# A change to a kernel

A Trainium2 kernel in raw Bass. Each change is traced through the code before it is run; then its result is given, and at the end why.

## The inputs

From the reference program:

~~~python
kernel_name = 'mk_conv_attn_hybrid_d2_conv_nhwc512_r4_d98976'
~~~

The reference program's inputs, by name, type and shape:

~~~text
x: float32 [16, 32, 32, 128]
L0_conv_qkv_w: float32 [384, 128]
L0_conv_q_bias: float32 [128]
L0_conv_v_bias: float32 [128]
L0_conv_logit_scale: float32 [16, 1, 1]
L0_conv_cpb_w1: float32 [128, 2]
L0_conv_cpb_b1: float32 [128]
L0_conv_cpb_w2: float32 [16, 128]
L0_conv_proj_w: float32 [128, 128]
L0_conv_proj_b: float32 [128]
L0_conv_norm1_g: float32 [128]
L0_conv_norm1_b: float32 [128]
L0_conv_fc1_w: float32 [512, 128]
L0_conv_fc1_b: float32 [512]
L0_conv_fc2_w: float32 [128, 512]
L0_conv_fc2_b: float32 [128]
L0_conv_norm2_g: float32 [128]
L0_conv_norm2_b: float32 [128]
L1_attn_Wqkv: float32 [128, 384]
L1_attn_Wout: float32 [128, 128]
L1_attn_bout: float32 [128]
L1_attn_conv_w: float32 [33, 1, 2, 16]
L1_ffn_gate_w: float32 [8, 128]
L1_ffn_gate_b: float32 [8]
L1_ffn_sw1: float32 [2, 512, 128]
L1_ffn_sb1: float32 [2, 512]
L1_ffn_sw2: float32 [2, 128, 512]
L1_ffn_sb2: float32 [2, 128]
L1_ffn_rw1: float32 [8, 512, 128]
L1_ffn_rb1: float32 [8, 512]
L1_ffn_rw2: float32 [8, 128, 512]
L1_ffn_rb2: float32 [8, 128]
~~~

## The kernel

This version passes the check below. Parts that the changes do not touch are left out, as marked.

~~~python
from contextlib import ExitStack
import math
import numpy as np
import concourse.bass as bass
from concourse import mybir
F32 = mybir.dt.float32
F16 = mybir.dt.float16
ALU = mybir.AluOpType
ACT = mybir.ActivationFunctionType
X = mybir.AxisListType.X
C = 128
P = 128
HW = 32
WS, SS = 8, 4
N = WS * WS
T = HW * HW
NP = T // P
NH, HD = 16, 8
# ... lines 19 to 32 left out
    def __init__(self, sem, per, by=1):
        self.sem, self.per, self.by = sem, per, by
    def at(self, turn, n):
        return turn * (self.per * self.by) + n * self.by
def window_constants():
# ... lines 38 to 42 left out
    ch, rr, cc = np.meshgrid(np.arange(2), np.arange(WS), np.arange(4), indexing="ij")
    y, x = rr.reshape(-1), (4 * ch + cc).reshape(-1)
    img = np.zeros((HW, HW), np.float32)
# ... lines 46 to 53 left out
    for kind in range(4):
        wy, half = (3 if kind >= 2 else 0), kind % 2
        for i in range(4):
            keys[:, i, kind, i, :] = -1.0
        for w in range(2):
# ... lines 59 to 61 left out
            if len(regions) > 1:
                for r, value in enumerate(regions):
                    queries[:, kind, :, 4 + 4 * w + r] = 10.0 * np.tile(m == value, 2)[:, None]
                    keys[:, 4 + 4 * w + r, kind, 2 * w:2 * w + 2, :] = 10.0 * (m == value)
    return rel, queries.reshape(P, 4, P), keys.reshape(P, 4, 4, N), y, x
def build(nc, NB, A, out):
    _, _, _, KY, KX = window_constants()
    with ExitStack() as ctx:
# ... lines 70 to 84 left out
        psum = ctx.enter_context(nc.psum_tensor("psum", [P, 8 * 512], F32))
# ... lines 86 to 89 left out
        def bank(i):
            return banks(i, 1)
        ident = sb("ident", [P, P])
        ident16 = sb("ident16", [P, P], F16)
# ... lines 94 to 107 left out
        ones16 = sb("ones16", [P, P], F16)
# ... lines 109 to 117 left out
        def phase_setup(c1, W):
            with ExitStack() as c2:
# ... lines 120 to 124 left out
                wqkT = keep("wqkT", [P, 3 * C])
# ... lines 126 to 131 left out
                qb2 = keep("qb2", [64, 2 * C], F16)
# ... lines 133 to 136 left out
                mx2 = keep("mx2", [P, 4, P], F16)
                selk = keep("selk", [P, 4, 4, N], F16)
                rpbx = keep("rpbx", [P, NH // 2, N])
# ... lines 140 to 170 left out
                with nc.Block() as block:
# ... lines 172 to 198 left out
                    def _(ac):
                        ac.wait_ge(s_ve, 1)
                        ac.activation(ls[:], ls[:], ACT.Exp).then_inc(s_ac, 1)
                        ac.wait_ge(s_pe, 1)
                        ac.activation(relh[:].rearrange("q a b -> q (a b)"), bank(0)[:, 0:225], ACT.Relu,
                                      bias=cpb1[:, 0:1]).then_inc(s_ac, 1)
# ... lines 205 to 209 left out
                        ac.activation(wvc[:], bank(3)[:, 0:C], ACT.Copy).then_inc(s_ac, 1)
# ... lines 211 to 217 left out
                    def _(ve):
# ... lines 219 to 223 left out
                        ve.tensor_tensor(projb[:], projb[:], bank(5)[:, 0:C], ALU.add).then_inc(s_ve, 1)
# ... lines 225 to 273 left out
        def phase_attention(c1, W):
# ... lines 275 to 278 left out
            wqkT, projT, g1, be1, qb2, pb2, msk, eps, mx2, selk, rpbx, vd = (
                W[k] for k in "wqkT projT g1 be1 qb2 pb2 msk eps mx2 selk rpbx vd".split())
            xw = sb("xw", [P, NP, C])
            xT = sb("xT", [P, 2, 4, 2, N])
            qk = sb("qk", [P, 2, 2, 2, C])
            sq = sb("sq", [P, 4 * C])
# ... lines 285 to 287 left out
            qm = sb("qm", [P, 2, 2, 2, 2, 2, N])
            mT = sb("mT", [P, 2, P], F16)
            pT = sb("pT", [P, 2, 4, 2, 2 * N])
            rs = sb("rs", [P, NH])
            on = sb("on", [P, 2, C])
            onT = sb("onT", [P, 2, P])
            h1 = sb("h1", [P, 2, C])
            st = sb("st", [P, 4, 6])
            mv = sb("mv", [P, 4, 2])
            rstd = sb("rstd", [P, 4])
# ... lines 298 to 315 stand in the diff
                    if isinstance(b, int):
                        b, p = b + p // NP, p % NP
                    else:
                        b, p = (b + p // NP if p // NP else b), p % NP
                    self.b, self.p = b, p
                    self.u, self.odd = p // 2, p % 2
                def real(self):
                    return not isinstance(self.b, int) or 0 <= self.b < NB
# ... lines 324 to 327 left out
                def kind(self):
                    return (2 if self.p >= 6 else 0) + self.odd
            def met(eng, s, q, n=1):
                if q.real():
                    eng.wait_ge(s.sem, (s.per * s.by) * NP * q.b + s.by * (s.per * q.p + n))
# ... lines 333 to 339 stand in the diff
            def written(eng, q):
                if q.real():
# ... lines 342 to 359 stand in the diff
                def _(sp):
                    def load(q):
                        if q.real():
                            met(sp, xb_ok, q - 8)
                            apart(sp)
                            unit(sp, xT_ps, q - 8)
                            apart(sp)
                            for q0, n, src in pieces(q, A["x"]):
                                sp.dma_start(xw[q0:q0 + n, q.p, :], src).then_inc(x_in[q.p].sem, 16)
# ... lines 369 to 375 stand in the diff
                            apart(sp)
                            for q0, n, dst in pieces(q, x1d):
                                sp.dma_start(dst, x1[q0:q0 + n, q.p, :]).then_inc(stored[q.p].sem, 16)
                    beats(sp, beat)
                    for p in range(NP):
                        written(sp, Pair(NB - 1, p))
# ... lines 382 to 387 stand in the diff
                            met(gp, mv_ok, q)
                            apart(gp)
                            gp.tensor_tensor(rstd[:, k:k + 1], mv[:, k, 1:2], eps[:, 0:1], ALU.add).then_inc(ve_ok.sem, 1)
# ... lines 391 to 406 stand in the diff
                    def value_rows(q):
                        if q.real():
                            met(ac, v_ps, q)
                            met(ac, o_ps, q - 8)
                            for k in range(2):
                                half = slice(64 * k, 64 * k + 64)
                                src = bank(5)[half, 256:512].rearrange("p (w h k d) -> p w h k d", w=2, k=2, d=HD)
                                i = ac.activation(vd[half, q.u, 2 * q.odd:2 * q.odd + 2, :, k, 0:HD], src[:, :, :, k, :], ACT.Copy)
                            i.then_inc(v_ok.sem, 1)
                    def masked(q, g):
                        if q.real():
                            ac.activation(qm[:, q.u % 2, :, g % 2, :, g // 2, :],
# ... lines 419 to 424 stand in the diff
                                met(ac, t_ps, q - 3)
                                ac.activation(kT[:, q.u % 2].rearrange("p a t -> p (a t)"), bank(4)[:, 2 * P:4 * P], ACT.Copy)\
                                    .then_inc(kT_ok.sem, 1)
                            masked(q, 0)
                            masked(q, 1)
# ... lines 430 to 439 stand in the diff
                            met(ac, pj_ps, q - 2)
                            ac.activation(onT[:, q.odd, :], bank(6)[:, 0:P], ACT.Copy).then_inc(onT_ok.sem, 1)
# ... lines 442 to 473 stand in the diff
                    C1, C2, ONE = 0.703952253, 2.38924456, 1.0 + 3.2e-7
                    def beat(s):
                        q = s - 2
                        if q.real():
                            met(ve, o_ps, q)
                            ve.reciprocal(rs[:], heads_out[:, :, HD]).then_inc(rs_ok.sem, 1)
                            met(ve, rs_ok, q)
                            met(ve, onT_ps, q - 2)
                            ve.tensor_tensor(on[:, q.odd, :].rearrange("p (h d) -> p h d", d=HD), heads_out[:, :, 0:HD],
                                             rs[:].unsqueeze(2).to_broadcast([P, NH, HD]), ALU.mult).then_inc(on_ok.sem, 1)
                        q = s + 1
                        if q.real():
                            met(ve, s_ps, q)
# ... lines 487 to 505 stand in the diff
                        y0, t = rsq[:, 0, :], rsq[:, 1, :]
                        q = s + 4
                        if not s.odd and q.real():
                            unit(ve, sq_ok, q)
                            ve.tensor_reduce(nrm[:], sq[:].rearrange("q (h d) -> q h d", d=HD), X, ALU.add)\
                                .then_inc(ss_ok.sem, 1)
                            unit(ve, ss_ok, q)
                            done(q, ve.tensor_scalar(nrm[:], nrm[:], 1e-24, None, ALU.max), 1)
                            done(q, ve.tensor_scalar(y0.bitcast(I32), nrm[:].bitcast(I32), -0.5, float(0x5F1FFFF9),
                                                     ALU.mult, ALU.add), 2)
                            done(q, ve.tensor_tensor(t, y0, y0, ALU.mult), 3)
                            done(q, ve.scalar_tensor_tensor(out=t, in0=t, scalar=-1.0, in1=nrm[:], op0=ALU.mult, op1=ALU.mult), 4)
                        q = s + 3
                        if s.odd and q.real():
# ... lines 520 to 523 left out
                            done(q, ve.scalar_tensor_tensor(out=y0, in0=t, scalar=1.5 * C1 * ONE, in1=y0, op0=ALU.add,
                                                            op1=ALU.mult), 8)
                            q3 = qk[:, q.u % 2].rearrange("p a k (h d) -> p (a k h) d", d=HD)
                            ve.tensor_tensor(q3, q3, y0.unsqueeze(2).to_broadcast([P, 4 * NH, HD]), ALU.mult)\
                                .then_inc(qn_ok.sem, 1)
                        q = s - 2
                        if q.real():
                            k = q.p % 4
                            y = bank(6)[:, P:2 * P]
                            met(ve, pj_ps, q)
                            ve.bn_stats(st[:, k, :], y).then_inc(st_ok.sem, 1)
                            met(ve, st_ok, q)
# ... lines 536 to 541 stand in the diff
                @block.tensor
                def _(pe):
                    high = lambda a: a.bitcast(BF16).rearrange("p (n two) -> p n two", two=2)[:, :, 1]
                    def rows(j):
                        return slice(32 * j, 32 * j + 32)
                    def half(w):
                        return slice(64 * w, 64 * w + 64)
# ... lines 549 to 555 stand in the diff
                                for j in range(4):
                                    i = pe.matmul(bank(j)[:, 64 * (2 * w + k):64 * (2 * w + k) + 64],
                                                  high(qm[rows(j), q.u % 2, q.odd, k, w].rearrange("p g t -> p (g t)")),
                                                  high(kT[rows(j), q.u % 2, q.odd, half(w)]), start=True, stop=True)
                        i.then_inc(s_ps.sem, 1)
                    def turned_scores(q):
                        met(pe, mx_ok, q + 1)
                        met(pe, mT_ok, q)
                        for w in range(2):
                            for k in range(2):
                                for j in range(4):
                                    pe.matmul(bank(j)[half(k), 256 + P * w:256 + P * w + P], selk[rows(j), q.kind(), 2 * w + k, :],
                                              mT[rows(j), q.odd, :], start=(w == 0), stop=False, skip_group_check=True)
# ... lines 569 to 572 left out
                                                  kT[rows(j), q.u % 2, q.odd, half(w)],
                                                  qm[rows(j), q.u % 2, q.odd, k, w].rearrange("p g t -> p (g t)"),
                                                  start=False, stop=(w == 1), skip_group_check=True)
# ... lines 576 to 584 stand in the diff
                                    h = 2 * j + g
                                    i = pe.matmul(bank(7)[half(w), 2 * (HD + 1) * h:2 * (HD + 1) * (h + 1)],
                                                  pT[:, q.odd, j, w, N * g:N * g + N],
                                                  vd[:, q.u, 2 * q.odd + w, h].rearrange("p k d -> p (k d)"), start=True, stop=True)
                        i.then_inc(o_ps.sem, 1)
                    def value_rows(q):
                        if q.real():
                            unit(pe, xT_ok, q)
                            met(pe, v_ok, q - 1)
                            for w in range(2):
                                i = pe.matmul(bank(5)[:, 256 + C * w:256 + C * w + C],
                                              xT[:, q.u % 2, 2 * q.odd + w].rearrange("p r t -> p (r t)"), wqkT[:, 2 * C:3 * C],
                                              start=True, stop=True)
                            i.then_inc(v_ps.sem, 1)
# ... lines 599 to 641 stand in the diff
                            pe.matmul(bank(6)[:, P:2 * P], onT[:, q.odd, :], projT[:], start=True, stop=False)
                            pe.matmul(bank(6)[:, P:2 * P], ones16[0:64, :], pb2[:], start=False, stop=True)\
                                .then_inc(pj_ps.sem, 1)
# ... lines 645 to 663 stand in the diff
            assert NB % 2 == 0
            with ExitStack() as c1:
                def sb(name, shape, dt=F32):
# ... lines 667 to 669 left out
                xh = sb("f_xh", [P, 2, 4 * P], F16)
                xl = sb("f_xl", [P, 2, 4 * P], F16)
# ... lines 672 to 675 left out
                rstd = sb("f_rstd", [P, 4])
                x_in = [signal(f"f_x_in{k}", 1, 16) for k in range(4)]
                stored = [signal(f"f_stored{k}", 1, 16) for k in range(4)]
                tr_ps, hi_ok, lo_ok, ve_ok, rstd_ok, xb_ok = (
                    signal("f_" + k, 1) for k in "tr_ps hi_ok lo_ok ve_ok rstd_ok xb_ok".split())
                h_ps, gl_ok, o_ps, st_ok, mv_ok, g_ok, x_ok = (
# ... lines 682 to 686 left out
                    def real(self):
                        return not isinstance(self.g, int) or 0 <= self.g < TURNS
# ... lines 689 to 695 left out
                def met(eng, s, q, n=1):
                    if q.real():
                        eng.wait_ge(s.sem, (s.per * s.by * 4) * q.g + s.by * (s.per * q.k + n))
                def chunk(eng, s, q, f):
                    met(eng, s, q + f // FC, f % FC + 1)
                def landed(eng, q):
                    if q.real():
                        eng.wait_ge(x_in[q.k].sem, 16 * (q.g + 1))
                def groups(eng, body):
# ... lines 705 to 711 stand in the diff
                        body(Group(TURNS - 1, k))
                    body(Group(TURNS, 0))
                with nc.Block() as block:
                    @block.sync
                    def _(sp):
                        def load(q):
                            if q.real():
                                p = q - 4
                                if p.real():
                                    sp.wait_ge(stored[p.k].sem, 16 * (p.g + 1))
                                    apart(sp)
                                sp.dma_start(xm[:, q.k], q.rows(x1d)).then_inc(x_in[q.k].sem, 16)
# ... lines 724 to 732 left out
                        for k in range(4):
                            sp.wait_ge(stored[k].sem, 16 * TURNS)
                    @block.gpsimd
                    def _(gp):
                        def group(s):
                            if s.real():
# ... lines 739 to 741 left out
                                gp.tensor_tensor(xm[:, s.k], xm[:, s.k], be2[:].unsqueeze(1).to_broadcast([P, 4, C]), ALU.add)\
                                    .then_inc(xb_ok.sem, 1)
                            q = s - 1
                            if q.real():
                                met(gp, mv_ok, q, 4)
                                apart(gp)
                                gp.tensor_tensor(rstd[:], mv[:, :, 1], eps[:, 0:4], ALU.add).then_inc(ve_ok.sem, 1)
                                met(gp, ve_ok, q)
                                apart(gp)
                                gp.tensor_tensor(rstd[:], rstd[:], nhalf[:, 0:4], ALU.pow).then_inc(rstd_ok.sem, 1)
                        groups(gp, group)
                    @block.scalar
                    def _(ac):
                        def group(s):
                            for f in range(FC):
# ... lines 757 to 762 left out
                                if f == 1 and q.real():
                                    met(ac, tr_ps, q)
                                    met(ac, h_ps, q - 2, 4)
                                    ac.activation(xh[:, q.r, :], bank(q.r), ACT.Copy).then_inc(hi_ok.sem, 1)
                        groups(ac, group)
                    @block.vector
                    def _(ve):
                        def group(s):
                            q = s - 1
                            def tile_stats(t):
                                y = bank(4 + q.r)[:, C * t:C * t + C]
                                ve.bn_stats(st[:, t, :], y).then_inc(st_ok.sem, 1)
                            def tile_spread(t):
                                met(ve, st_ok, q, t + 1)
                                apart(ve)
                                ve.bn_aggr(mv[:, t, :], st[:, t, :]).then_inc(mv_ok.sem, 1)
# ... lines 779 to 806 left out
                    def _(pe):
                        def turn(q):
                            if q.real():
# ... lines 810 to 813 left out
                                i.then_inc(tr_ps.sem, 1)
# ... lines 815 to 826 left out
                        def output(q, f):
                            if q.real():
# ... lines 829 to 836 left out
                                i.then_inc(o_ps.sem, 1)
# ... lines 838 to 844 left out
        def phase_landmarks(lnT, klA, xA, xTA, yA, stR, stC):
            assert NB % 2 == 0
            TURNS = NB // 2
            with ExitStack() as c1:
# ... lines 849 to 853 left out
                rstd = sb("l_rstd", [P, NP])
# ... lines 855 to 870 left out
                st_ok, mv_ok, xn_ok = (signal("l_" + k, NP) for k in ("st_ok", "mv_ok", "xn_ok"))
                var_ok, rstd_ok, lnT_ok, kl_ps, s2_ps, d2_ok, e2_ok, m2_ok, x_ok, xT_ps, xT_ok, xkeep_ok = (
                    signal("l_" + k, 1) for k in ("var_ok rstd_ok lnT_ok kl_ps s2_ps d2_ok e2_ok m2_ok x_ok xT_ps xT_ok "
                                                  "xkeep_ok").split())
                lt_ps, lt_ok, kT_ps, kT_ok, v_ps, v_ok, bar_ok, r2_ok = (
# ... lines 876 to 885 left out
                    def real(self):
                        return not isinstance(self.g, int) or 0 <= self.g < TURNS
# ... lines 888 to 893 left out
                def met(eng, s, q, n=1):
                    if q.real():
                        eng.wait_ge(s.sem, (s.per * s.by * 8) * q.g + s.by * (s.per * q.k + n))
                def known(eng, s, q, n=1):
                    if q.real():
                        eng.wait_ge(s.sem, (s.per * s.by * 2) * q.g + s.by * (s.per * q.odd + n))
                def steps(eng, body):
# ... lines 901 to 907 stand in the diff
                        body(Step(TURNS - 1, k))
                def stages(j):
                    x = j + 6
                    return x, x - 4, x + 4, x.h
                with nc.Block() as block:
# ... lines 913 to 919 stand in the diff
                    @block.gpsimd
                    def _(gp):
                        def step(j):
# ... lines 923 to 930 left out
                            if stage == 2 and z.real():
                                known(gp, var_ok, z)
                                gp.tensor_tensor(rstd[:], rstd[:], nhalf[:, 0:NP], ALU.pow).then_inc(rstd_ok.sem, 1)
                        steps(gp, step)
                    @block.scalar
                    def _(ac):
                        def step(j):
# ... lines 938 to 949 left out
                            if stage == 0 and y.real():
                                known(ac, d2_ok, y)
                                ac.activation(e2[:], e2[:], ACT.Exp).then_inc(e2_ok.sem, 1)
                            if stage == 0 and x.real():
                                known(ac, lnT_ok, x - 4)
                                known(ac, v_ps, x - 4, 2)
                                for u in range(2):
                                    known(ac, lt_ps, x, u + 1)
                                    ac.activation(lt[:, 512 * u:512 * u + 512], bank(7), ACT.Copy).then_inc(lt_ok.sem, 1)
                            if stage in (1, 2) and x.real():
# ... lines 960 to 962 left out
                                ac.activation(kT[x.odd][:, 512 * u:512 * u + 512], bank(7), ACT.Copy).then_inc(kT_ok.sem, 1)
                            if stage == 1 and y.real():
                                known(ac, xT_ps, y)
                                ac.activation(xTA[:, y.image(), :], bank(7)[0:LM, :], ACT.Copy).then_inc(xT_ok.sem, 1)
                        steps(ac, step)
                    @block.vector
                    def _(ve):
                        def step(j):
# ... lines 971 to 997 left out
                            def value_rows(u):
                                known(ve, v_ps, x, u + 1)
                                ve.tensor_copy(v[x.odd][:, 4 * u:4 * u + 4, :].rearrange("p t c -> p (t c)"), bank(7))\
                                    .then_inc(v_ok.sem, 1)
# ... lines 1002 to 1008 left out
                            if stage == 0 and y.real():
                                known(ve, e2_ok, y)
                                ve.tensor_reduce(r2[:], e2[:], X, ALU.add).then_inc(r2_ok.sem, 1)
# ... lines 1012 to 1027 left out
                            if stage == 2 and z.real():
                                known(ve, t_land, z)
                                for t in range(NP):
                                    ve.bn_stats(st[:, t, :], t_in[:, t, :]).then_inc(st_ok.sem, 1)
                                for t in range(NP):
                                    known(ve, st_ok, z, t + 1)
                                    apart(ve)
                                    ve.bn_aggr(mv[:, t, :], st[:, t, :]).then_inc(mv_ok.sem, 1)
                                known(ve, mv_ok, z, NP)
                                ve.tensor_scalar(rstd[:], mv[:, :, 1], 1e-5, None, ALU.add).then_inc(var_ok.sem, 1)
# ... lines 1038 to 1051 left out
                    def _(pe):
                        def step(j):
# ... lines 1054 to 1062 left out
                            def values(u):
# ... lines 1064 to 1066 left out
                                i.then_inc(v_ps.sem, 1)
# ... lines 1068 to 1109 left out
                            if stage == 1 and y.real():
# ... lines 1111 to 1116 left out
                                i.then_inc(xT_ps.sem, 1)
# ... lines 1118 to 1135 left out
        def phase_pinv(xA, xTA, yA, zA, stR, stC):
            G = min(4, NB)
            with ExitStack() as c1:
# ... lines 1139 to 1159 left out
                z_ok = signal("p_z_ok", G)
                GROUPS = NB // G
                first = lambda g: isinstance(g, int) and g == 0
                last = lambda g: isinstance(g, int) and g == GROUPS - 1
# ... lines 1164 to 1170 stand in the diff
                def slot(n, i):
                    return (n % 2) * 4 + i
                with nc.Block() as block:
                    @block.sync
# ... lines 1175 to 1187 left out
                    def _(ac):
                        def bring(g):
                            for i in range(G):
                                if not first(g):
                                    ac.wait_ge(prod.sem, prod.at(g - 1, i + 1))
                                ac.activation(xts[:, i, :], xTA[:, g * G + i, :], ACT.Copy).then_inc(xt_in.sem, 1)
# ... lines 1194 to 1199 left out
                    def _(ve):
# ... lines 1201 to 1218 left out
                        def group(g):
                            def ident_minus(i, k, n):
                                ps = bank(slot(n, i))[:, 0:4 * (LM + AD)].rearrange("p (h j) -> p h j", h=4)[:, :, 0:LM]
                                eye = i64[:, k, :].unsqueeze(1).to_broadcast([P, 4, LM])
                                if k == 2:
                                    ve.scalar_tensor_tensor(out=tm[:, i], in0=ps, scalar=-0.25, in1=eye, op0=ALU.mult,
                                                            op1=ALU.add).then_inc(t_ok.sem, 1)
# ... lines 1226 to 1254 left out
                    def _(pe):
                        pe.wait_ge(s_m, 2)
                        pe.transpose(bank(0)[0:1, 0:P], mxs[:, 0:1], ident[:])
                        pe.transpose(bank(0)[0:1, P:P + LM], mxs[0:LM, 1:2], ident[0:LM, 0:LM]).then_inc(s_mt, 1)
# ... lines 1259 to 1301 left out
        def phase_mix(lnT, klA, zA, posA, wts):
            assert NB % 2 == 0
            TURNS = NB // 2
            with ExitStack() as c1:
# ... lines 1306 to 1319 left out
                on = sb("m_on", [P, 2, C])
# ... lines 1321 to 1325 left out
                rstd = sb("m_rstd", [P, NP])
# ... lines 1327 to 1356 left out
                lt_in, klm_ok, tb_ok, var_ok, rstd_ok, keep_ok, lo_ok, lg_ps, ex_ok, cwT_ps, b_ps, r_out = (
# ... lines 1358 to 1361 left out
                mv_ok, xn_ok = signal("m_mv_ok", NP), signal("m_xn_ok", NP)
# ... lines 1363 to 1367 left out
                s_ps, mx_ok, d_ok, e_ok, eT_ps, eT_ok, o_ps, r_ok, on_ok, onT_ps, onT_ok, w_ps, t2_ok, st_ok = (
# ... lines 1369 to 1376 left out
                    def real(self):
                        return not isinstance(self.g, int) or 0 <= self.g < TURNS
# ... lines 1379 to 1384 left out
                def met(eng, s, q):
                    if q.real():
                        eng.wait_ge(s.sem, (s.by * 16) * q.g + s.by * (q.k + 1))
                def known(eng, s, q, n=1):
                    if q.real():
                        eng.wait_ge(s.sem, (s.per * s.by * 2) * q.g + s.by * (s.per * q.odd + n))
                def tiles(eng, body):
# ... lines 1392 to 1398 stand in the diff
                        body(Tile(TURNS - 1, k))
                    for k in range(2 * NP):
                        body(Tile(TURNS, k))
                LOADS = ((tri, "tri"), (bout, "bout"), (b2r, "b2r"), (b2s, "b2s"), (tri16, "tri16"),
                         (ebase, "ebase"), (rconst, "rconst"), (rid16, "rid16"))
                with nc.Block() as block:
                    @block.sync
                    def _(sp):
# ... lines 1407 to 1423 left out
                        sp.wait_ge(stored.sem, stored.at(NB, 0))
                    @block.gpsimd
                    def _(gp):
# ... lines 1427 to 1438 left out
                        def step(j):
                            x, y, w = j + NP, j - NP, j - 2 * NP
                            if j.t == 0 and y.real():
                                known(gp, var_ok, y)
                                gp.tensor_tensor(rstd[:], rstd[:], nhalf[:, 0:NP], ALU.pow).then_inc(rstd_ok.sem, 1)
# ... lines 1444 to 1460 left out
                            if j.t == 3 and x.real():
                                known(gp, t_land, x)
                                gp.tensor_tensor(t_in[x.odd][:], t_in[x.odd][:], bout[:].unsqueeze(1).to_broadcast([P, NP, C]),
                                                 ALU.add).then_inc(tb_ok.sem, 1)
# ... lines 1465 to 1489 left out
                        for k in range(2):
                            gp.wait_ge(sent[k].sem, sent[k].at(TURNS, 0))
                    @block.scalar
                    def _(ac):
                        def step(j):
# ... lines 1495 to 1501 left out
                            if q.real():
                                met(ac, onT_ps, q)
                                met(ac, w_ps, q - 2)
                                ac.activation(onT[:, q.r, :], bank(0)[:, 0:P], ACT.Copy).then_inc(onT_ok.sem, 1)
                            q = j + 1
                            if q.real():
                                met(ac, d_ok, q)
                                ac.activation(e1[:, q.r], e1[:, q.r], ACT.Exp).then_inc(e_ok.sem, 1)
# ... lines 1510 to 1514 left out
                            if j.t == 1 and x.real():
                                met(ac, w_ps, j - 2)
                                ac.activation(lt[x.odd][:], lnT[:, x.image(), :], ACT.Copy).then_inc(lt_in.sem, 1)
# ... lines 1518 to 1774 left out
        def phase_experts(lnT, posA, wts):
# ... lines 1776 to 1778 left out
            with ExitStack() as c1:
# ... lines 1780 to 1833 left out
                with nc.Block() as block:
                    @block.sync
                    def _(sp):
# ... lines 1837 to 1846 left out
                        def load(s):
                            f = sp.value_load(tab[0:1, 1, s:s + 1], min_val=0, max_val=NE * RJ)
                            if s >= 3:
                                sp.wait_ge(h_ps, FC * (s - 2))
                            sp.dma_start_transpose(xt[:, s % 3], xs[bass.ds(f * TG, TG), :]).then_inc(xt_in[s % 3], 16)
# ... lines 1852 to 1893 left out
                    def _(ac):
                        ac.wait_ge(tab_ok, 2)
                        for c in range(NC):
# ... lines 1897 to 1899 left out
                            bias = b1[:, own if routed(c) else e, f:f + 1]
# ... lines 1901 to 2103 left out
    I = {k: np.asarray(v) for k, v in inp.items()}
# ... lines 2105 to 2151 left out
def kernel(**inputs):
# ... lines 2153 to 2158 left out
    NB = arrays["in_x"].shape[0]
# ... lines 2160 to 2163 left out
~~~

## The check

Each version is built for the chip and then run in the instruction-level simulator with its race detector on. The run must end, and the outputs must be finite and agree with the reference within bounds. A version can fail by a data race, a semaphore race, a deadlock, NaN or inf, wrong values, a read of memory that it has not written, or a refusal by the build. The simulator fills memory that was never written with NaN and refuses most reads of bytes that still belong to an earlier tile.

## Change 1, to the kernel above

~~~diff
--- before.py
+++ after.py
@@ -298,18 +298,17 @@
             x1 = sb("x1", [P, NP, C])
             beside = psum[:, 0:4 * 512].rearrange("q (j c) -> q j c", j=4)
             heads, turned = beside[:, :, 0:256], beside[:, :, 256:512]
-            bias = rpbx[:].rearrange("p (j g) n -> p j (g n)", j=4)
+            maxima = bank(7)[:, 256:320].bitcast(F16)
             heads_out = bank(7)[:, 0:NH * (HD + 1)].rearrange("q (h d) -> q h d", d=HD + 1)
             psig = lambda name, per=1, by=1: signal("w_" + name, per, by)
             x_in = [psig(f"x_in{p}", 1, 16) for p in range(NP)]
             stored = [psig(f"stored{p}", 1, 16) for p in range(NP)]
-            (s_ps, mx_ok, mT_ps, mT_ok, t_ps, pe_ok, o_ps, pd_ok, rs_ok, on_ok, onT_ps, onT_ok, v_ps, v_ok, pj_ps, st_ok, mv_ok, h_ok, ve_ok, rstd_ok,
+            (s_ps, mx_ok, mT_ps, mT_ok, t_ps, pr_ok, pe_ok, o_ps, rs_ok, on_ok, onT_ps, onT_ok, v_ps, v_ok, pj_ps, st_ok, mv_ok, h_ok, hr_ok, ve_ok, rstd_ok,
              xb_ok, x1_ok) = (psig(k) for k in (
-                 "s_ps mx_ok mT_ps mT_ok t_ps pe_ok o_ps pd_ok rs_ok on_ok onT_ps onT_ok v_ps v_ok pj_ps st_ok mv_ok h_ok ve_ok rstd_ok "
+                 "s_ps mx_ok mT_ps mT_ok t_ps pr_ok pe_ok o_ps rs_ok on_ok onT_ps onT_ok v_ps v_ok pj_ps st_ok mv_ok h_ok hr_ok ve_ok rstd_ok "
                  "xb_ok x1_ok").split())
             xT_ps, xT_ok, qk_ps, qk_ok, sq_ok, ss_ok, qn_ok, tr_ps, kT_ok = (
                 psig(k) for k in "xT_ps xT_ok qk_ps qk_ok sq_ok ss_ok qn_ok tr_ps kT_ok".split())
-            pr_ok = psig("pr_ok", 2)
             qm_ok, newton = psig("qm_ok", 4), psig("newton", 8)
             class Pair:
                 def __init__(self, b, p):
@@ -333,7 +332,7 @@
             def unit(eng, s, q, n=1):
                 if q.real():
                     eng.wait_ge(s.sem, (s.per * s.by) * (NP // 2) * q.b + s.by * (s.per * q.u + n))
-            PIECES = [4] * 6 + [8] * 2
+            PIECES = [1, 2] * 3 + [2, 4]
             def landed(eng, q):
                 if q.real():
                     eng.wait_ge(x_in[q.p].sem, 16 * PIECES[q.p] * (q.b + 1))
@@ -342,18 +341,24 @@
                     eng.wait_ge(stored[q.p].sem, 16 * PIECES[q.p] * (q.b + 1))
             def pieces(q, dram):
                 img = dram[q.b].rearrange("(y x) c -> y x c", y=HW)
-                wy = q.p // 2
-                for w in range(2):
-                    for ch in range(2):
-                        x0 = (WS * (2 * (q.p % 2) + w) + 4 * ch + SS) % HW
-                        q0 = 64 * w + 32 * ch
-                        if wy < 3:
-                            yield q0, 32, img[8 * wy + SS:8 * wy + SS + 8, x0:x0 + 4, :]
-                        else:
-                            yield q0, 16, img[28:32, x0:x0 + 4, :]
-                            yield q0 + 16, 16, img[0:4, x0:x0 + 4, :]
+                wy, x0 = q.p // 2, 2 * WS * (q.p % 2) + SS
+                for y, ny, y0 in (((0, 8, 8 * wy + SS),) if wy < 3 else ((0, 4, 28), (4, 4, 0))):
+                    for q0, nx, xi in (((16 * y, 16, x0),) if not q.odd else ((12 * y, 12, x0), (96 + 4 * y, 4, 0))):
+                        yield q0, ny * nx, img[y0:y0 + ny, xi:xi + nx, :]
+            def to_squares(q, cols):
+                if not q.odd:
+                    yield slice(0, P), cols.rearrange("p (k y x) -> p y k x", k=4, x=4)
+                else:
+                    yield slice(0, 96), cols[:, 0:96].rearrange("p (k y x) -> p y k x", k=3, x=4)
+                    yield slice(96, P), cols[:, 96:P]
+            def from_squares(q, cols):
+                if not q.odd:
+                    yield slice(0, P), cols.rearrange("p (y k x) -> p k y x", k=4, x=4)
+                else:
+                    yield slice(0, 96), cols[:, 0:96].rearrange("p (y k x) -> p k y x", k=3, x=4)
+                    yield slice(96, P), cols[:, 96:P]
             def beats(eng, body):
-                for s in range(-5, NP * NB + 4):
+                for s in range(-7, NP * NB + 4):
                     body(Pair(0, s))
             with nc.Block() as block:
                 @block.sync
@@ -369,7 +374,7 @@
                     for p in range(3):
                         load(Pair(0, p))
                     def beat(s):
-                        load(s + 8)
+                        load(s + 10)
                         q = s - 3
                         if q.real():
                             met(sp, x1_ok, q)
@@ -382,6 +387,11 @@
                 @block.gpsimd
                 def _(gp):
                     def beat(s):
+                        if s.real():
+                            met(gp, pr_ok, s)
+                            p = pT[:, s.odd]
+                            e = rpbx[:].rearrange("p (j g) n -> p j (g n)", j=4).unsqueeze(2).to_broadcast([P, 4, 2, 2 * N])
+                            gp.tensor_tensor(p, p, e, ALU.mult).then_inc(pe_ok.sem, 1)
                         q = s - 2
                         if q.real():
                             k = q.p % 4
@@ -391,16 +401,20 @@
                             met(gp, ve_ok, q)
                             gp.tensor_tensor(rstd[:, k:k + 1], rstd[:, k:k + 1], nhalf[:, 0:1], ALU.pow)\
                                 .then_inc(rstd_ok.sem, 1)
-                        q = s + 4
+                        q = s + 3
                         if q.real():
                             landed(gp, q)
                             written(gp, q - 8)
                             gp.tensor_tensor(x1[:, q.p, :], xw[:, q.p, :], be1[:], ALU.add).then_inc(xb_ok.sem, 1)
-                        if s.real():
-                            met(gp, pr_ok, s)
-                            p = pT[:, s.odd, 0:2]
-                            e = bias[:, 0:2].unsqueeze(2).to_broadcast([P, 2, 2, 2 * N])
-                            gp.tensor_tensor(p, p, e, ALU.mult).then_inc(pe_ok.sem, 1)
+                        q = s - 2
+                        if q.real():
+                            k = q.p % 4
+                            met(gp, rstd_ok, q)
+                            met(gp, h_ok, q)
+                            gp.tensor_tensor(h1[:, q.odd, :], h1[:, q.odd, :], rstd[:, k:k + 1].to_broadcast([P, C]), ALU.mult)\
+                                .then_inc(hr_ok.sem, 1)
+                            met(gp, hr_ok, q)
+                            gp.tensor_tensor(x1[:, q.p, :], h1[:, q.odd, :], x1[:, q.p, :], ALU.add).then_inc(x1_ok.sem, 1)
                     beats(gp, beat)
                 @block.scalar
                 def _(ac):
@@ -419,6 +433,12 @@
                                           bank(4)[:, 0:2 * P].rearrange("p (a w t) -> p a w t", a=2, w=2), ACT.Copy, scale=msk[:, g:g + 1]).then_inc(qm_ok.sem, 1)
                     def beat(s):
                         if not s.odd:
+                            q = s + 6
+                            if q.real():
+                                unit(ac, xT_ps, q)
+                                met(ac, v_ps, q - 3)
+                                ac.activation(xT[:, q.u % 2], bank(5)[:, 0:2 * P].rearrange("p (a t) -> p a t", t=N).unsqueeze(2)
+                                              .to_broadcast([P, 4, 2, N]), ACT.Copy).then_inc(xT_ok.sem, 1)
                             q = s + 2
                             if q.real():
                                 unit(ac, tr_ps, q)
@@ -430,10 +450,10 @@
                         else:
                             q = s + 5
                             if q.real():
-                                unit(ac, xT_ps, q)
-                                met(ac, v_ps, q - 3)
-                                ac.activation(xT[:, q.u % 2], bank(5)[:, 0:2 * P].rearrange("p (a t) -> p a t", t=N).unsqueeze(2)
-                                              .to_broadcast([P, 4, 2, N]), ACT.Copy).then_inc(xT_ok.sem, 1)
+                                unit(ac, qk_ps, q)
+                                unit(ac, tr_ps, q - 4)
+                                ac.activation(qk[:, q.u % 2].rearrange("p a k c -> p (a k c)"), bank(4), ACT.Copy)\
+                                    .then_inc(qk_ok.sem, 1)
                         q = s - 2
                         if q.real():
                             met(ac, onT_ps, q)
@@ -442,32 +462,22 @@
                         if not s.odd:
                             masked(s + 2, 2)
                             masked(s + 2, 3)
-                        if s.real():
-                            met(ac, t_ps, s)
-                            met(ac, o_ps, s - 2)
-                            for f in range(2):
-                                ac.activation(pT[:, s.odd, 2 * f:2 * f + 2].rearrange("p j w n -> p j (w n)"), turned[:, 2 * f:2 * f + 2],
-                                              ACT.Exp).then_inc(pr_ok.sem, 1)
-                        if not s.odd:
-                            value_rows(s + 5)
                         q = s + 1
                         if q.real():
                             met(ac, mT_ps, q)
                             met(ac, t_ps, q - 2)
-                            ac.activation(mT[:, q.odd, :], bank(5)[:, 0:64].bitcast(F16), ACT.Copy).then_inc(mT_ok.sem, 1)
+                            ac.activation(mT[:, q.odd, :], maxima, ACT.Copy).then_inc(mT_ok.sem, 1)
+                        if s.real():
+                            met(ac, t_ps, s)
+                            met(ac, o_ps, s - 2)
+                            ac.activation(pT[:, s.odd].rearrange("p j w n -> p j (w n)"), turned, ACT.Exp).then_inc(pr_ok.sem, 1)
+                        value_rows(s + 6)
                         q = s + 5
-                        if s.odd:
-                            if q.real():
-                                unit(ac, qk_ps, q)
-                                unit(ac, tr_ps, q - 4)
-                                ac.activation(qk[:, q.u % 2].rearrange("p a k c -> p (a k c)"), bank(4), ACT.Copy)\
-                                    .then_inc(qk_ok.sem, 1)
-                            value_rows(q)
-                            if q.real():
-                                unit(ac, qk_ok, q)
-                                unit(ac, ss_ok, q - 2)
-                                ac.activation(sq[:], qk[:, q.u % 2].rearrange("p a k c -> p (a k c)"), ACT.Square)\
-                                    .then_inc(sq_ok.sem, 1)
+                        if s.odd and q.real():
+                            unit(ac, qk_ok, q)
+                            unit(ac, ss_ok, q - 2)
+                            ac.activation(sq[:], qk[:, q.u % 2].rearrange("p a k c -> p (a k c)"), ACT.Square)\
+                                .then_inc(sq_ok.sem, 1)
                     beats(ac, beat)
                 @block.vector
                 def _(ve):
@@ -487,19 +497,6 @@
                             met(ve, mT_ps, q - 2)
                             ve.tensor_reduce(mx2[:, q.kind(), :].rearrange("p (j r) -> p j r", j=4)[:, :, 0:4],
                                              heads.rearrange("q j (g m) -> q j g m", g=4), X, ALU.max).then_inc(mx_ok.sem, 1)
-                        if s.real():
-                            met(ve, pr_ok, s, 2)
-                            p = pT[:, s.odd, 2:4]
-                            e = bias[:, 2:4].unsqueeze(2).to_broadcast([P, 2, 2, 2 * N])
-                            ve.tensor_tensor(p, p, e, ALU.mult).then_inc(pd_ok.sem, 1)
-                        q = s - 3
-                        if q.real():
-                            k = q.p % 4
-                            met(ve, rstd_ok, q)
-                            met(ve, xb_ok, q)
-                            met(ve, h_ok, q)
-                            ve.scalar_tensor_tensor(out=x1[:, q.p, :], in0=h1[:, q.odd, :], scalar=rstd[:, k:k + 1],
-                                                    in1=x1[:, q.p, :], op0=ALU.mult, op1=ALU.add).then_inc(x1_ok.sem, 1)
                         def done(q, i, n):
                             i.then_inc(newton.sem, 1)
                             unit(ve, newton, q, n)
@@ -536,6 +533,7 @@
                             apart(ve)
                             ve.bn_aggr(mv[:, k, :], st[:, k, :]).then_inc(mv_ok.sem, 1)
                             met(ve, mv_ok, q)
+                            met(ve, x1_ok, q - 2)
                             ve.scalar_tensor_tensor(out=h1[:, q.odd, :], in0=y, scalar=mv[:, k, 0:1], in1=g1[:],
                                                     op0=ALU.subtract, op1=ALU.mult).then_inc(h_ok.sem, 1)
                     beats(ve, beat)
@@ -549,7 +547,7 @@
                     def scores(q):
                         unit(pe, kT_ok, q)
                         unit(pe, qm_ok, q, 4)
-                        met(pe, pr_ok, q - 2, 2)
+                        met(pe, pr_ok, q - 2)
                         met(pe, mx_ok, q - 1)
                         for w in range(2):
                             for k in range(2):
@@ -576,9 +574,9 @@
                         i.then_inc(t_ps.sem, 1)
                     def sums(q):
                         met(pe, pe_ok, q)
-                        met(pe, pd_ok, q)
                         met(pe, v_ok, q)
                         met(pe, on_ok, q - 1)
+                        met(pe, mT_ok, q + 2)
                         for j in range(4):
                             for g in range(2):
                                 for w in range(2):
@@ -599,43 +597,46 @@
                     def beat(s):
                         if (s + 1).real():
                             scores(s + 1)
-                        q = s + 2
-                        if not s.odd and q.real():
-                            unit(pe, qn_ok, q)
-                            unit(pe, qk_ok, q + 2)
-                            for k in range(2):
+                        if s.odd:
+                            q = s + 5
+                            if q.real():
+                                unit(pe, xT_ok, q)
+                                unit(pe, kT_ok, q - 4)
+                                unit(pe, qm_ok, q - 4, 4)
                                 for a in range(2):
-                                    i = pe.transpose(bank(4)[:, P * (2 * k + a):P * (2 * k + a) + P], qk[:, q.u % 2, a, k, :],
-                                                     ident[:])
-                            i.then_inc(tr_ps.sem, 1)
-                        q = s + 5
-                        if not s.odd:
-                            met(pe, mT_ok, s)
-                            value_rows(q)
-                        elif q.real():
-                            landed(pe, q)
-                            landed(pe, q + 1)
-                            met(pe, v_ok, q - 1)
-                            met(pe, mT_ok, s)
-                            for a in range(2):
-                                i = pe.transpose(bank(5)[:, P * a:P * a + P], xw[:, q.p + a, :], ident[:])
-                            i.then_inc(xT_ps.sem, 1)
+                                    o = bank(4)[:, 2 * C * a:2 * C * a + 2 * C]
+                                    x = xT[:, q.u % 2, 2 * a:2 * a + 2].rearrange("p w r t -> p (w r t)")[:, N:3 * N]
+                                    pe.matmul(o, x, wqkT[:, 0:2 * C], start=True, stop=False)
+                                    i = pe.matmul(o, ones16[0:64, :], qb2[:], start=False, stop=True)
+                                i.then_inc(qk_ps.sem, 1)
+                        else:
+                            q = s + 2
+                            if q.real():
+                                unit(pe, qn_ok, q)
+                                unit(pe, qk_ok, q + 2)
+                                for k in range(2):
+                                    for a in range(2):
+                                        i = pe.transpose(bank(4)[:, P * (2 * k + a):P * (2 * k + a) + P], qk[:, q.u % 2, a, k, :],
+                                                         ident[:])
+                                i.then_inc(tr_ps.sem, 1)
+                            value_rows(s + 6)
                         q = s - 2
                         if q.real():
                             met(pe, on_ok, q)
                             met(pe, h_ok, q - 1)
-                            pe.transpose(bank(6)[:, 0:P], on[:, q.odd, :], ident[:]).then_inc(onT_ps.sem, 1)
+                            for r, cols in from_squares(q, bank(6)[:, 0:P]):
+                                i = pe.transpose(cols, on[r, q.odd, :], ident[r, r])
+                            i.then_inc(onT_ps.sem, 1)
                         if s.real():
                             turned_scores(s)
                         q = s + 1
                         if q.real():
                             met(pe, mx_ok, q)
                             met(pe, mT_ok, q - 1)
-                            if s.odd:
-                                unit(pe, xT_ok, s + 5)
-                            else:
-                                met(pe, v_ok, s + 5)
-                            pe.transpose(bank(5)[:, 0:64].bitcast(F16), mx2[:, q.kind(), :], ident16[:]).then_inc(mT_ps.sem, 1)
+                            met(pe, on_ok, q - 3)
+                            pe.transpose(maxima, mx2[:, q.kind(), :], ident16[:]).then_inc(mT_ps.sem, 1)
+                        if s.odd:
+                            value_rows(s + 6)
                         q = s - 2
                         if q.real():
                             met(pe, onT_ok, q)
@@ -645,19 +646,15 @@
                         q = s - 1
                         if q.real():
                             sums(q)
-                        q = s + 5
+                        q = s + 7
                         if s.odd and q.real():
-                            unit(pe, xT_ok, q)
-                            unit(pe, kT_ok, q - 4)
-                            unit(pe, qm_ok, q - 4, 4)
+                            landed(pe, q)
+                            landed(pe, q + 1)
+                            met(pe, v_ok, q - 1)
                             for a in range(2):
-                                o = bank(4)[:, 2 * C * a:2 * C * a + 2 * C]
-                                x = xT[:, q.u % 2, 2 * a:2 * a + 2].rearrange("p w r t -> p (w r t)")[:, N:3 * N]
-                                pe.matmul(o, x, wqkT[:, 0:2 * C], start=True, stop=False)
-                                i = pe.matmul(o, ones16[0:64, :], qb2[:], start=False, stop=True)
-                            i.then_inc(qk_ps.sem, 1)
-                            met(pe, mT_ok, s + 1)
-                            value_rows(q)
+                                for r, cols in to_squares(q + a, bank(5)[:, P * a:P * a + P]):
+                                    i = pe.transpose(cols, xw[r, q.p + a, :], ident[r, r])
+                            i.then_inc(xT_ps.sem, 1)
                     beats(pe, beat)
         def phase_mlp(W):
             TURNS = NB // 2
@@ -705,7 +702,7 @@
                     for k in range(-1, 4 * min(2, TURNS - 1)):
                         body(Group(0, k))
                     if TURNS > 3:
-                        with eng.Fori(2, TURNS - 1) as g:
+                        for g in range(2, TURNS - 1):
                             for k in range(4):
                                 body(Group(g, k))
                     for k in range(4):
@@ -901,7 +898,7 @@
                     for k in range(-8, 8):
                         body(Step(0, k))
                     if TURNS > 2:
-                        with eng.Fori(1, TURNS - 1) as g:
+                        for g in range(1, TURNS - 1):
                             for k in range(8):
                                 body(Step(g, k))
                     for k in range(8 if TURNS > 1 else 0):
@@ -913,7 +910,7 @@
                     @block.sync
                     def _(sp):
                         sp.dma_start(t_in[:], mid[0].rearrange("(t p) c -> p t c", p=P)).then_inc(t_land.sem, 16)
-                        with sp.Fori(1, NB) as b:
+                        for b in range(1, NB):
                             sp.wait_ge(lt_ps.sem, lt_ps.at(b, 0))
                             apart(sp)
                             sp.dma_start(t_in[:], mid[b].rearrange("(t p) c -> p t c", p=P)).then_inc(t_land.sem, 16)
@@ -1164,7 +1161,7 @@
                 def groups(eng, body):
                     body(0)
                     if GROUPS > 2:
-                        with eng.Fori(1, GROUPS - 1) as g:
+                        for g in range(1, GROUPS - 1):
                             body(g)
                     if GROUPS > 1:
                         body(GROUPS - 1)
@@ -1392,7 +1389,7 @@
                     for k in range(-NP, 16 * min(2, TURNS - 1)):
                         body(Tile(0, k))
                     if TURNS > 3:
-                        with eng.Fori(2, TURNS - 1) as g:
+                        for g in range(2, TURNS - 1):
                             for k in range(16):
                                 body(Tile(g, k))
                     for k in range(16):
~~~

### Trace

1. Hunks in order.
- Declarations: `bias` goes; `maxima = bank(7)[:, 256:320].bitcast(F16)`; `pd_ok` out, `hr_ok` in; `pr_ok` becomes 1 per pair.
- `PIECES`, `pieces`: window pairs load and store in image order; new `to_squares`, `from_squares`; beats start at -7.
- SP: `load(s + 10)`.
- Pool: multiplies the whole of `pT`; `xb_ok` at s+3; takes over the final `h1*rstd + x1`.
- ACT: xT copy to even beats (s+6), qk copy first on odd beats, `mT` before the exp, one exp per pair, `value_rows(s + 6)` every beat.
- DVE: loses its `pT` half and the `x1` op; gains wait `x1_ok, q - 2`.
- PE: qk right after `scores(s + 1)` on odd beats, value rows at s+6, xT transposes at s+7, permuted transposes, `maxima` in bank 7.
- Other phases: `Fori` becomes Python `range`.

2. Pieces. Even p: x from 4, 16 wide, 8 rows, partition 16y+x, one DMA. Odd p: 12 wide from x=20 (partitions 0..95) and 4 wide from x=0 (96+4y+x), two DMAs. For wy=3 rows 28..31 and 0..3 double this: 2 and 4. `[1, 2] * 3 + [2, 4]` gives 1,2,1,2,1,2,2,4, which matches. Split starts: 64 even; 48 and 112 odd; each y=4 part has 64, 48 or 16 partitions. All 128 are covered.

3. Permutation. The old order was 32k+4y+x. `to_squares` even: partition 16y+4k+x is emitted in order (y,k,x) into a view of (k y x), so it lands at 32k+4y+x. Odd: 12y+4k+x with k<3 goes to 32k+4y+x, and 96+4y+x stays. `from_squares` emits (k,y,x) into (y k x): column 16y+4k+x or 12y+4k+x. `onT` columns, and so the rows of `y` and `h1`, are in image order, as are `xw` and `x1`. Values agree.

4. Are the split transposes legal? `xw[r, ...]` with r=0:96 and 96:128, identity `ident[r, r]` of 96x96 and 32x32; outputs [128,96] and [128,32]. Start partitions 0 and 96 are permitted ones. fp32 output goes to its own addresses in three free dims; the pairing trouble belongs to 1- and 2-byte transposes. Does the pair hit the row-tile collision in bank 5 or 6? The Trainium skill's PSUM page measures that for different row tiles of one tiling mode. A 96-row operand exceeds a 64-row tile and needs the full-height tile, which includes rows 96..127, so the 32-row operand does not sit beside it. How the builder compares a 4-D output with a 2-D identity is not printed; this remains a risk.

5. Bank 7. PE beat s writes `maxima` for s+1 after `met(pe, on_ok, q - 3)` = on_ok(s-2), so DVE has finished with heads_out of s-2. ACT copies it; `sums(s-1)` waits `mT_ok, q + 2` = mT_ok(s+1). DVE reads after o_ps(s-1), and the next maxima waits on_ok(s-1). Columns 0..143 and 256..319 are disjoint. Every engine change has a wait.

6. Bank 5. xT(s+7) on odd s waits v_ok(s+6), after ACT's last value read. ACT copies at beat s+1; value_rows of that pair waits unit xT_ok, and the second waits v_ok(q-1). xT slot reuse: ACT waits v_ps(q-3), the last reader of the same slot (pairs q-4, q-3); the qk matmuls on it came earlier in PE order. Without the maxima here the dropped xT_ok/v_ok waits guard nothing.

7. Bank 4. Odd s: qk(s+5) waits kT_ok(s+1) and four qm_ok of s+1. Even s: tr(s+2) waits qk_ok(s+4), ACT's copy on beat s-1. The `qk` slot is rewritten after tr_ps(q-4). That leaves bank 4 exclusive at each step.

8. Banks 0-3. scores(s+1) waits pr_ok(s-1), now a single exp over all four banks, and mx_ok(s). turned_scores(s) waits mx_ok(s+1). exp(s) waits t_ps(s). Thus DVE and ACT reads never overlap there. No reader asks for a second pr_ok.

9. `pT`. exp(s) waits o_ps(s-2); Pool waits pr_ok(s); shapes are [P,4,2,128] on both sides, as `rpbx` is [P,8,64] regrouped to [P,4,128]. PE waits pe_ok. Operands are SBUF only, legal for Pool.

10. Removed DVE waits (rstd_ok, xb_ok, h_ok at s-3). Can `bn_aggr` overwrite `mv[:, k]` while Pool reads q-4? On the previous beat DVE waited x1_ok(q-3), which follows ve_ok(q-3) on Pool. That covers q-4. `h1[:, q.odd]` is rewritten after x1_ok(q-2), which follows Pool's last read of it.

11. Does Pool's `x1` add see its own earlier be1 sum without an xb_ok wait? It waits `hr_ok, q`, the completion of a much later Pool instruction, and both touch the same partitions, so each core serves its own. `h1*rstd` waits rstd_ok and h_ok. The store waits x1_ok; the next xb write waits written(q-8).

12. Start. SP loads 0,1,2, then 3 at s=-7. PE s=-7 (p=1, odd): xT of 0,1, both landed. s=-6: ACT copies xT, PE value 0. s=-5: qk(0), value 1, then xT(2) after v_ok(1). ACT at -5 does qk and square; DVE at -4 and -3 does Newton; tr(0) at -2 needs qk_ok(2), made at -3. kT(0) at -2, scores(0) at -1. Nothing is read early.

13. Middle beat, cycle search, s even. ACT: xT(s+6) needs the end of PE beat s-1; kT(s+2) needs PE tr, placed before PE's wait on onT; mT(s+1) needs mT_ps; exp(s) needs t_ps(s), earlier in PE order; value copy needs v_ps(s+6). PE: value_rows(s+6) needs ACT's first item; turned_scores needs mT_ok(s) from beat s-1 and DVE mx(s+1), which needs only s_ps; sums needs pe_ok(s-1), Pool's first item in beat s-1. Odd s: ACT starts with qk_ps(s+5), PE's second item; xT at the end waits v_ok(s+6), whose source value_rows was issued before. DVE's x1_ok(s-4) comes from Pool beat s-2. All edges point backward.

14. SP: load(s+10) waits xb_ok(s+2), Pool beat s-1, and xT_ps(s+2), PE much earlier. Pool's xb(s+3) needs written(s-5), SP beat s-2, whose load needs xb_ok(s), Pool beat s-3. No ring. The last beat, 8NB+3, covers s-3 of the last pair; `real()` drops the others.

15. Bank 6: onT transposes wait h_ok(q-1); pj follows onT_ok; `on` is guarded by onT_ps(q-2).

16. Unrolled loops: the same bounds, integer g and b; `real`, `first`, `last` accept integers in range. Semaphore totals are the same. Left-out loop bodies are not judged.

17. Weighing: every moved buffer has a closing wait and the order of beats has no cycle. The riskiest new access is `maxima` in bank 7, closed by `met(pe, on_ok, q - 3)` and `met(pe, mT_ok, q + 2)`. The residue is a builder or detector objection to the split, permuted transposes. A pass is forecast.

Verdict before the run: it passes the check (chance of passing: 79 in 100).

### Result

The version failed with a data race.

~~~text
PsumBankConflict: PSUM bank conflict (core 0): PE WRITE(psum) and the earlier Activation READ(psum) both use PSUM bank 0, partitions 0-31, and nothing orders them: the earlier instruction is Activation instruction #1155 and engine PE is only synchronized with Activation instructions through #1154.
Prior Instruction I-6272 : ACT Activation wait:S[w_o_ps]>=125 out=[dt.float32@pT_set:[[2048, 128], [1, 1024]]] in=[dt.float32@psum_set+256:[[4096, 128], [512, 4], [1, 256]], 0, 1, 0] func=ActivationFunctionType.Exp  update:S[w_pr_ok]++1
Current Instruction I-22050 :  PE Matmult wait:S[w_mT_ok]>=128 out=[dt.float32@psum_set+256:[[4096, 64], [1, 128]]] in=[dt.float16@mT_set+128:[[256, 32], [1, 128]], dt.float16@selk_set+768:[[1024, 32], [1, 64]]] start_tensor_calc=True stop_tensor_calc=False tile_size=(32, 64) tile_position=(0, 0) 
~~~

## Trying a fix

The message sets the first `turned_scores(127)` matmul (its `w_mT_ok` wait of 128) against `exp(126)` (its `w_o_ps` wait of 125), Activation #1155. Both touch bank 0. The change moved the `mT` copy of `s + 1` ahead of `exp(s)`, so `mT_ok(127)` reaches PE only through #1154. Before, that wait also covered `exp(126)`. In middle beats `scores(s + 1)` still waits `pr_ok(s - 1)` before `turned_scores(s)`. Pair 127 is likely the last: `scores(128)` is then skipped, and its wait with it. Step 8 missed this end. A repair must make `turned_scores(q)` itself wait for `pr_ok(q - 1)`. Moving the exp back would undo the intended order. The other printed PSUM writers in the closing beats keep the waits that they need.

~~~diff
--- before.py
+++ after.py
@@ -558,4 +558,5 @@
                         i.then_inc(s_ps.sem, 1)
                     def turned_scores(q):
+                        met(pe, pr_ok, q - 1)
                         met(pe, mx_ok, q + 1)
                         met(pe, mT_ok, q)
~~~

`exp(q - 1)` increments `pr_ok` on completion, so its read of banks 0 to 3 ends before the first turned write. In middle beats the count repeats one that `scores(q + 1)` already waited for. In the last beat `exp(126)` needs only `t_ps(126)` and `o_ps(124)`, both from earlier PE beats, so no ring forms. The next increment follows `t_ps(q)`. The remaining risk lies in the unrolled later phases, which this stop may have hidden. Chance of passing: 86 in 100.

The patched version passed the check.

The pass confirms that the missing order in the closing beat is cured. In middle beats the wait adds none, and the change stays whole. What is given up is the faulty overlap. The forecast's `exp(126)` "needs only" two counts, but it also queues behind `mT(127)`, which needs `mT_ps(127)` from PE beat 126; no ring follows. The new wait bites in PE beat 127, which is not the last beat: `beats` runs on to 131. Pair 127 is the last pair, not just likely so: were pair 128 real, `scores(128)` would have waited for `pr_ok(126)` first. Nor must the wait stand in `turned_scores` itself: an unguarded wait for that count anywhere before it in the beat would do. No run tested the other hunks alone, and the patched version was not run on a chip.

## Why change 1 failed

The deciding rule is the message's: two engines that use one bank and partitions must be ordered. The earlier order drew on ScalarE's strict FIFO, which the Trainium skill's PSUM page states: a count from the later `mT` copy implied the earlier exp. On a chip, that page says, an overlap raises `PSUM_COLLISION` and spoils the read; PE's write can also overwrite the part of the exp's input that is not yet read. Whether real timing overlaps was not run.

The trace in hindsight. Step 8 went wrong: "scores(s+1) waits pr_ok(s-1)" and "turned_scores(s) waits mx_ok(s+1)". Both hold only while pair s+1 exists. The step asked whether DVE and ACT reads overlap and never asked what orders PE's `turned_scores(s)` against ACT's read for `exp(s-1)`.

Step 1 recorded "`mT` before the exp", but no step listed what the old order had supplied to waiters on `mT_ok`. Step 14 ran the tail only for SP and the last output; "`real()` drops the others" was taken as harmless, although dropping `scores(8NB)` also drops its waits. Its last beat is off by one as well: the store of pair 8NB-1 falls in SP beat 8NB+2, and in beat 8NB+3 `s - 3` is no longer real. Step 13's claim that mx(s+1) "needs only s_ps" is false too: DVE also waits for `mT_ps, q - 2` and queues behind the `on` of s-2. Those counts come from earlier PE beats, so no cycle follows.

Writing out PE beat 8NB-1 from the printed code would have shown it: no `scores`, no `mx_ok`, the `onT` transposes of 8NB-3, whose waits cover no exp later than that of 8NB-3, then `mT_ok(8NB-1)`, which ACT now raises before the exp of 8NB-2. Step 17's "every moved buffer has a closing wait" is therefore false for banks 0-3. The patched version supplies that wait inside `turned_scores`, where no guard on the next pair can drop it.

To carry over. When two instructions on one FIFO engine are swapped, list which waits on the second relied on it to cover the first. Retrace this in the beats at both ends of the loop, where a `real()` guard drops a block together with its waits.
